# Second layer norm's aggregation delayed by one trip of the batch loop, with padded statistics buffers, and reordered exps, value fills and their waits

A Trainium2 kernel in raw Bass, reviewed for correctness before it was run.

## The reference

~~~python
import numpy as np
import jax
import jax.numpy as jnp
def _softmax(x, axis=-1):
    return jax.nn.softmax(x, axis=axis)
def _gelu(x):
    return jax.nn.gelu(x, approximate=True)
def _silu(x):
    return jax.nn.silu(x)
def _sigmoid(x):
    return jax.nn.sigmoid(x)
def _layernorm(x, axis=-1, eps=1e-05):
    m = jnp.mean(x, axis=axis, keepdims=True)
    v = jnp.var(x, axis=axis, keepdims=True)
    return (x - m) / jnp.sqrt(v + eps)
def _scatter_add(tgt, idx, src, axis=0):
    return tgt.at[idx].add(src)
def _segment_sum(src, seg, n):
    return jax.ops.segment_sum(src, seg, n)
kernel_name = 'mk_seq_preln_d1_jaxref_r8_4eab13'
def setup_inputs(seed: int=0):
    np.random.seed(seed)
    _w = jnp.asarray
    def _L0_attn_setup():
        import jax, jax.numpy as jnp
        import numpy as np
        EMBED_DIM = 128
        BLOCK_SIZE = 256
        key = jax.random.key(seed)
        kx, kk, kq, kv = jax.random.split(key, 4)
        s = 1.0 / np.sqrt(EMBED_DIM)
        x = jax.random.normal(kx, (4, BLOCK_SIZE, EMBED_DIM), dtype=jnp.float32)
        Wk = jax.random.uniform(kk, (EMBED_DIM, EMBED_DIM), jnp.float32, -s, s)
        Wq = jax.random.uniform(kq, (EMBED_DIM, EMBED_DIM), jnp.float32, -s, s)
        Wv = jax.random.uniform(kv, (EMBED_DIM, EMBED_DIM), jnp.float32, -s, s)
        return {'x': x, 'Wk': Wk, 'Wq': Wq, 'Wv': Wv}
    _L0_attn_in = _L0_attn_setup()
    def _L0_ffn_setup():
        import jax, jax.numpy as jnp
        import numpy as np
        B, S, DIM = (2, 256, 128)
        HID = 256
        E, NSH, TOPK = (8, 2, 2)
        def _ffn(x, w1, w2, w3):
            return jax.nn.silu(x @ w1.T) * (x @ w3.T) @ w2.T
        key = jax.random.key(seed)
        ks = jax.random.split(key, 8)
        sc = 0.02
        return {'x': jax.random.normal(ks[0], (B, S, DIM), jnp.float32), 'router_w': jax.random.normal(ks[1], (E, DIM), jnp.float32) * sc, 'expert_bias': jnp.zeros((E,), jnp.float32), 'w1': jax.random.normal(ks[2], (E, HID, DIM), jnp.float32) * sc, 'w3': jax.random.normal(ks[3], (E, HID, DIM), jnp.float32) * sc, 'w2': jax.random.normal(ks[4], (E, DIM, HID), jnp.float32) * sc, 'sw1': jax.random.normal(ks[5], (NSH, HID, DIM), jnp.float32) * sc, 'sw3': jax.random.normal(ks[6], (NSH, HID, DIM), jnp.float32) * sc, 'sw2': jax.random.normal(ks[7], (NSH, DIM, HID), jnp.float32) * sc}
    _L0_ffn_in = _L0_ffn_setup()
    _d = {'L0_attn_x': _L0_attn_in['x'], 'L0_attn_Wk': _L0_attn_in['Wk'], 'L0_attn_Wq': _L0_attn_in['Wq'], 'L0_attn_Wv': _L0_attn_in['Wv'], 'L0_ffn_router_w': _L0_ffn_in['router_w'], 'L0_ffn_expert_bias': _L0_ffn_in['expert_bias'], 'L0_ffn_w1': _L0_ffn_in['w1'], 'L0_ffn_w3': _L0_ffn_in['w3'], 'L0_ffn_w2': _L0_ffn_in['w2'], 'L0_ffn_sw1': _L0_ffn_in['sw1'], 'L0_ffn_sw3': _L0_ffn_in['sw3'], 'L0_ffn_sw2': _L0_ffn_in['sw2']}
    _x0 = _d['L0_attn_x']
    _d['L0_attn_x'] = jax.random.normal(jax.random.fold_in(jax.random.key(seed), 1), (4, 1024, 128), dtype=_x0.dtype)
    del _x0
    return _d
def reference(L0_attn_x, L0_attn_Wk, L0_attn_Wq, L0_attn_Wv, L0_ffn_router_w, L0_ffn_expert_bias, L0_ffn_w1, L0_ffn_w3, L0_ffn_w2, L0_ffn_sw1, L0_ffn_sw3, L0_ffn_sw2):
    def _L0_attn_ref(x, Wk, Wq, Wv):
        import jax, jax.numpy as jnp
        import numpy as np
        EMBED_DIM = 128
        BLOCK_SIZE = 256
        B, T, C = x.shape
        K = jnp.einsum('btc,kc->btk', x, Wk)
        Q = jnp.einsum('btc,kc->btk', x, Wq)
        V = jnp.einsum('btc,kc->btk', x, Wv)
        scores = jnp.einsum('bqc,bkc->bqk', Q, K) / jnp.sqrt(jnp.float32(C))
        causal = jnp.tril(jnp.ones((T, T), dtype=bool))
        scores = jnp.where(causal, scores, -jnp.inf)
        weights = jax.nn.softmax(scores, axis=-1)
        out = jnp.einsum('bqk,bkc->bqc', weights, V)
        return out
    def _L0_ffn_ref(x, router_w, expert_bias, w1, w3, w2, sw1, sw3, sw2):
        import jax, jax.numpy as jnp
        import numpy as np
        B, S, DIM = (2, 256, 128)
        HID = 256
        E, NSH, TOPK = (8, 2, 2)
        def _ffn(x, w1, w2, w3):
            return jax.nn.silu(x @ w1.T) * (x @ w3.T) @ w2.T
        bs, sl, d = x.shape
        xf = x.reshape(-1, d)
        shared = jnp.zeros_like(xf)
        for i in range(sw1.shape[0]):
            shared = shared + _ffn(xf, sw1[i], sw2[i], sw3[i])
        logits = xf @ router_w.T + expert_bias
        rw, sel = jax.lax.top_k(logits, TOPK)
        rw = jax.nn.softmax(rw.astype(jnp.float32), axis=-1).astype(x.dtype)
        onehot = jax.nn.one_hot(sel, E, dtype=x.dtype)
        combine = jnp.einsum('tk,tke->te', rw, onehot)
        def body(acc, ew):
            e1, e3, e2, cw = ew
            acc = acc + cw[:, None] * _ffn(xf, e1, e2, e3)
            return (acc, None)
        out, _ = jax.lax.scan(body, jnp.zeros_like(xf), (w1, w3, w2, combine.T))
        out = out + shared
        return out.reshape(bs, sl, -1)
    x = L0_attn_x
    x = x + _L0_attn_ref(_layernorm(x, axis=-1), L0_attn_Wk, L0_attn_Wq, L0_attn_Wv)
    x = x + _L0_ffn_ref(_layernorm(x, axis=-1), L0_ffn_router_w, L0_ffn_expert_bias, L0_ffn_w1, L0_ffn_w3, L0_ffn_w2, L0_ffn_sw1, L0_ffn_sw3, L0_ffn_sw2)
    return x
_drawn_inputs = setup_inputs
def setup_inputs(seed=0):
    import zlib
    import numpy as np
    out = dict(_drawn_inputs(seed))
    spreads = {'L0_ffn_expert_bias': (0.0, 0.8)}
    factors = {'L0_ffn_router_w': 8.0,
     'L0_ffn_w1': 8.0,
     'L0_ffn_w3': 8.0,
     'L0_ffn_w2': 8.0,
     'L0_ffn_sw1': 4.847,
     'L0_ffn_sw3': 4.826,
     'L0_ffn_sw2': 4.836}
    for name, (base, spread) in spreads.items():
        noise = np.random.default_rng([zlib.crc32(name.encode()), seed]).standard_normal(out[name].shape)
        drawn = base * np.exp(spread * noise) if base else spread * noise
        out[name] = jnp.asarray(drawn.astype(out[name].dtype))
    for name, factor in factors.items():
        out[name] = (out[name] * factor).astype(out[name].dtype)
    return out
~~~

## The kernel before

This version passed the check below.

Parts that the change does not touch are left out, as marked.

~~~python
from contextlib import ExitStack
import concourse.bass as bass
from concourse import mybir
F32 = mybir.dt.float32
F32R = mybir.dt.float32r
BF16 = mybir.dt.bfloat16
I32 = mybir.dt.int32
U32 = mybir.dt.uint32
ALU = mybir.AluOpType
ACT = mybir.ActivationFunctionType
AXX = mybir.AxisListType.X
P = 128
CREDIT = 3
EPS = 1e-5
MASKED = -3.0e38
def done(n):
    return n + 1 + CREDIT
class Chain:
    def __init__(self, eng, sem, per):
        self.eng, self.sem, self.per = eng, sem, per
    def start(self, n):
        self.base, self.k = CREDIT + n * self.per, 0
    def inc(self, ins):
        self.k += 1
        ins.then_inc(self.sem, 1)
    def link(self, ins):
        self.inc(ins)
        self.wait()
    def wait(self):
        self.eng.wait_ge(self.sem, self.base + self.k)
    def end(self):
        self.wait()
        assert self.k == self.per, self.k
def build(nc, x, wk, wq, wv, router_w, expert_bias, w1, w3, w2, sw1, sw3, sw2, out, xbuf, ybuf):
    B, T, C = x.shape
    E, HID, _ = w1.shape
    NSH = sw1.shape[0]
    NX = NSH + E
    NTOK = B * T
    NT = NTOK // P
    TB = T // P
    KTOP = 2
    REGION = NTOK + P
    ROW = C + 2
    SLOTS = 4 * -(-((KTOP * NTOK + E * (P - 1)) // P) // 4)
    PAIRS = SLOTS // 2
    SPARE = SLOTS - KTOP * NTOK // P
    GT = 4
    NG = NT // GT
    WCOLS = 2 * HID + HID // P * C
    WBLK = WCOLS // P
    SCALE = float(C) ** -0.5
# ... lines 53 to 55 left out
    with ExitStack() as ctx:
        def sb(name, shape, dt=F32):
            return ctx.enter_context(nc.sbuf_tensor(name, shape, dt))
        def sem(name):
            return ctx.enter_context(nc.semaphore(name))
# ... lines 61 to 67 left out
        SM = 3 * C
# ... lines 69 to 87 left out
        yT_hi = sb("yT_hi", [P, T], F32R)
        yT_lo = sb("yT_lo", [P, T], F32R)
        v_hi = sb("v_hi", [P, T], F32R)
        v_lo = sb("v_lo", [P, T], F32R)
        prob = [sb(f"prob{n}", [P, T]) for n in range(2)]
        pT_hi = [sb(f"pT_hi{n}", [P, T], F32R) for n in range(2)]
        pT_lo = [sb(f"pT_lo{n}", [P, T], F32R) for n in range(2)]
        nmax = sb("nmax", [P, TB])
        rsum = sb("rsum", [P, TB])
        rinv = sb("rinv", [P, TB])
        stats2 = sb("stats2", [P, TB, 6])
        mv2 = sb("mv2", [P, TB, 2])
        veps2 = sb("veps2", [P, NT])
        mean2 = sb("mean2", [P, NT])
        rstd2 = sb("rstd2", [P, NT])
        shift2 = sb("shift2", [P, NT])
        xrow = [[sb(f"xrow{k}{n}", [P, GT, ROW]) for n in range(2)] for k in range(KTOP)]
        x2T_hi = [sb(f"x2T_hi{n}", [P, GT * P], F32R) for n in range(2)]
        x2T_lo = [sb(f"x2T_lo{n}", [P, GT * P], F32R) for n in range(2)]
        logitT = sb("logitT", [E, GT * P])
        logit = sb("logit", [P, GT, E])
        top = sb("top", [P, GT, 8])
        topi = sb("topi", [P, GT, 8], U32)
        topf = sb("topf", [P, KTOP, GT])
        hot = sb("hot", [P, KTOP, GT, E])
        hot_b = sb("hot_b", [P, GT, E], BF16)
        gap = sb("gap", [P, GT])
# ... lines 115 to 147 left out
        NC = 8
        CT = NT // NC
        RING = 4
# ... lines 151 to 154 left out
        ps = ctx.enter_context(nc.psum_tensor("ps", [P, 8 * 512], F32))
# ... lines 156 to 159 left out
        WHALF = WCOLS // 2
        def w_halves(a, b, j):
            return a[:, bass.ds(NSH + 2 * b + j // 2, 1), j % 2 * WHALF:(j % 2 + 1) * WHALF].rearrange("p o c -> p (o c)")
        ORDER = [n // 2 if n % 2 == 0 else TB - 1 - n // 2 for n in range(TB)]
# ... lines 164 to 168 left out
        FILL_BANK = (7, 1, 7, 1, 4, 5)
        CH = [sum(len(chunks(m)) for m in range(k)) for k in range(TB)]
        NCH = CH[-1] + len(chunks(TB - 1))
# ... lines 172 to 174 left out
            eng.sem_inc(S["passed"], 1)
        s_x0 = sem("s_x0")
        s_x1 = sem("s_x1")
        s_small = sem("s_small")
        s_raw = [sem(f"s_raw{n}") for n in range(2)]
        s_pad0 = sem("s_pad0")
        s_rows = [sem(f"s_rows{n}") for n in range(2)]
        s_padw = sem("s_padw")
        s_xg = [sem(f"s_xg{n}") for n in range(4)]
        s_yw = [sem(f"s_yw{n}") for n in range(4)]
        s_yb = [sem(f"s_yb{n}") for n in range(NC)]
        s_out = [sem(f"s_out{n}") for n in range(2)]
        names = ("c_fin row1 wfT wfhi wflo c_const c_norm2 c_yid c_st1 rinv c_st2 c_rt1 c_rt2 c_tab c_tab2 tabr c_cnt c_n2 zeroed padpos pow1 pow2 passed const wT whi wlo smT smhi smlo st1 norm1 score nmax prob pT pThi pTlo pv x2 "
                 "fill fhi flo st2 norm2 shift2 t2 t2hi t2lo lt lthi r3 rt1 rk rt2 tanh rows_sent "
                 "gu silu mul hhi hlo yT yThi back addb tab tx xhi xlo emeta eh esilu emul eth ehhi ehlo ey eyout "
                 "ysent yall fin0 fin").split()
        S = {n: sem("s_" + n) for n in names}
        block = ctx.enter_context(nc.Block())
        def credit(eng, *which):
            for n in which:
                eng.sem_inc(S[n], CREDIT)
        @block.sync
        def _(sp):
            sp.dma_start(x_all[:, 0:TB, :], x_rows[:, 0:TB, :]).then_inc(s_x0, 16)
            for n, w in enumerate((wq, wk, wv)):
                sp.dma_start(wqkv[:, n, :], w).then_inc(s_small, 16)
            sp.wait_ge(S["zeroed"], 1)
            sp.dma_start(rw_raw[0:E, :], router_w).then_inc(s_small, 16)
            sp.dma_start(bias_col[:], expert_bias.rearrange("(e o) -> e o", o=1)).then_inc(s_small, 16)
# ... lines 204 to 208 left out
            for n in range(NSH):
                load_expert(n, sw1[n:n + 1], sw3[n:n + 1], sw2[n:n + 1])
            sp.dma_start(x_all[:, TB:NT, :], x_rows[:, TB:NT, :]).then_inc(s_x1, 16)
            with sp.Fori(0, B) as b:
                for k in range(2):
                    sp.wait_ge(S["wT"], done(k))
                    sp.wait_ge(S["wfT"], done(4 * b + 2 * k - 3))
                    e = bass.ds(2 * b + k, 1)
                    load_expert(k, w1[e, :, :], w3[e, :, :], w2[e, :, :])
            sp.wait_ge(S["const"], 1)
            for n in range(8):
                r = E * REGION + n * P
                sp.dma_start(xbuf[r:r + P, :], padrow[:]).then_inc(s_pad0, 16)
            sp.wait_ge(s_pad0, 8 * 16)
            sp.wait_ge(S["padpos"], 1)
            for e in range(E):
                r = sp.value_load(padpos[0:1, e:e + 1], min_val=0, max_val=E * REGION - P)
                sp.dma_start(xbuf[bass.ds(r, P), :], padrow[:]).then_inc(s_padw, 16)
            sp.wait_ge(s_padw, E * 16)
            sp.wait_ge(S["tabr"], 1)
            first = [sp.value_load(slot_ri[0:1, q:q + 1], min_val=0, max_val=E * REGION + 7 * P) for q in range(4)]
            for par in range(2):
# ... lines 231 to 254 left out
        def _(pl):
            credit(pl, "c_const", "c_norm2", "c_yid", "pow1", "pow2", "ysent", "rows_sent")
            pl.memset(rw_raw[:], 0.0).then_inc(S["zeroed"], 1)
            cc = Chain(pl, S["c_const"], 0)
            cc.start(0)
# ... lines 260 to 262 left out
            for a, pattern, per_part in ((iota_e, [[1, E]], 0), (region0, [[REGION, E]], 0), (iota_s, [[1, SLOTS]], 0), (row_id, [[NTOK, KTOP], [P, NT]], 1)):
                cc.inc(pl.iota(a[:], pattern=pattern, base=0, channel_multiplier=per_part,
                               allow_small_or_imprecise_dtypes=True))
            cc.wait()
            for a in (ident, ident_b):
                cc.inc(pl.affine_select(out=a[:], in_=a[:], compare_op=ALU.not_equal, fill=1.0, base=0,
# ... lines 269 to 271 left out
                                        pattern=[[-1, P]], channel_multiplier=1))
            cc.inc(pl.affine_select(out=lower[:], in_=lower[:], compare_op=ALU.is_ge, fill=0.0, base=0,
                                    pattern=[[1, E], [-1, E]], channel_multiplier=0))
            cc.inc(pl.iota(padrow[:, C:C + 1].bitcast(I32), pattern=[[0, 1]], base=KTOP * NTOK, channel_multiplier=0))
            cc.wait()
            pl.nop().then_inc(S["const"], 1)
            def rstd_1():
                pl.tensor_tensor(rstd[:], veps[:], mhalf[:], ALU.pow).then_inc(S["pow1"], 1)
            def rstd_2(b):
                pl.wait_ge(S["st2"], done(b))
                alone(pl)
                bt = bass.ds(b * TB, TB)
                pl.tensor_tensor(rstd2[:, bt], veps2[:, bt], mhalf[:], ALU.pow).then_inc(S["pow2"], 1)
            pl.wait_ge(S["st1"], done(0))
            rstd_1()
            with pl.Fori(0, B - 1) as b:
                pl.wait_ge(S["st1"], done(b + 1))
                rstd_1()
                rstd_2(b)
            rstd_2(B - 1)
            c2 = Chain(pl, S["c_norm2"], KTOP)
            def row_names(i, off):
                g, par = 2 * i + off, off % 2
                c2.start(g)
                for k in range(KTOP):
                    c2.inc(pl.tensor_copy(xrow[k][par][:, :, C].bitcast(I32), row_id[:, k, bass.ds(g * GT, GT)]))
                c2.end()
            def send(i, off):
                g, par = 2 * i + off, off % 2
                pl.wait_ge(S["row1"], done(KTOP * g + 1))
                pl.wait_ge(S["rt2"], done(g))
                alone(pl)
                for t in range(GT):
                    for k in range(KTOP):
                        pl.indirect_dma_start(
                            out=xbuf, out_offset=bass.IndirectOffsetOnAxis(ap=pos[par][:, k, t:t + 1], axis=0),
                            in_=xrow[k][par][:, t, :], in_offset=None).then_inc(s_rows[par], 16)
            def sent(i, off):
                pl.wait_ge(s_rows[off % 2], (i + off // 2 + 1) * GT * KTOP * 16)
# ... lines 311 to 351 left out
        def _(act):
            credit(act, "c_n2", "norm2", "row1", "wfhi", "whi", "smhi", "prob", "pThi", "fhi", "t2hi", "lthi", "tanh", "silu", "hhi", "yThi",
                   "xhi", "esilu", "ehhi")
            for n, factor in enumerate((1.0, SCALE, 1.0)):
                act.wait_ge(S["smT"], done(0))
                act.activation(sm_hi[:, n * C:(n + 1) * C], bank(7, C, n * C), ACT.Copy, scale=factor).then_inc(S["smhi"], 1)
            for n in range(NSH):
                act.wait_ge(S["wT"], done(n))
                act.activation(w_hi[:, n, :], bank(2 + 2 * n, WCOLS), ACT.Copy).then_inc(S["whi"], 1)
            def wf_hi(b, j):
                act.wait_ge(S["wfT"], done(4 * b + j))
                alone(act)
                act.activation(w_halves(w_hi, b, j), bank(7, WHALF), ACT.Copy).then_inc(S["wfhi"], 1)
            def fill_hi(b, f):
                act.wait_ge(S["fill"], done(6 * b + f))
                dst = (xT_hi, yT_hi, v_hi)[f // 2]
                if f < 4:
                    act.wait_ge(S["score"], done(TB * b - 1))
                else:
                    act.wait_ge(S["pv"], done(TB * b - 1))
                act.activation(dst[:, f % 2 * 512:f % 2 * 512 + 512], bank(FILL_BANK[f]), ACT.Copy).then_inc(S["fhi"], 1)
            def exp(b, k):
                i, n = ORDER[k], TB * b + k
                act.wait_ge(S["nmax"], done(n))
                act.wait_ge(S["pT"], done(NCH * b + (CH[k - 1] if k else 0) - 1))
                act.wait_ge(S["rinv"], done(n - 2))
                act.activation(prob[k % 2][:, 0:(i + 1) * P], bank(2 * (k % 2), (i + 1) * P), ACT.Exp,
                               bias=nmax[:, i:i + 1], accum_out=rsum[:, i:i + 1]).then_inc(S["prob"], 1)
            def pT_split(b, k, h):
                bk, j0, j1 = chunks(k)[h]
                act.wait_ge(S["pT"], done(NCH * b + CH[k] + h))
                act.wait_ge(S["pv"], done(TB * b + k - 2))
                act.activation(pT_hi[k % 2][:, j0 * P:j1 * P], bank(bk, (j1 - j0) * P), ACT.Copy).then_inc(S["pThi"], 1)
            c_n2 = Chain(act, S["c_n2"], GT)
            def normalise2(i, off):
# ... lines 387 to 389 left out
                    n = bass.ds(g * GT + t, 1)
                    c_n2.inc(act.activation(xn[:, par * GT + t, :], tile_of(x_all, g * GT + t), ACT.Identity,
                                            bias=shift2[:, n], scale=rstd2[:, n]))
                c_n2.end()
                act.nop().then_inc(S["norm2"], 1)
            def t2_hi(i, off, bk=6):
                g = 2 * i + off
                act.wait_ge(S["t2"], done(g))
                act.activation(x2T_hi[off % 2][:], bank(bk), ACT.Copy).then_inc(S["t2hi"], 1)
            def first_exps(b):
                exp(b, 0)
                fill_hi(b, 4)
                fill_hi(b, 5)
                exp(b, 1)
            def batch_act(b, more):
                pT_split(b, 0, 0)
                wf_hi(b, 0)
                for k in range(2, TB):
                    for h in range(len(chunks(k - 1))):
                        pT_split(b, k - 1, h)
                    if k == 3:
                        wf_hi(b, k - 1)
                    exp(b, k)
                    if k == 2 or k == 4:
                        wf_hi(b, k - 1)
                    if not more and k == 5:
# ... lines 416 to 437 left out
            def rows(i, off):
# ... lines 439 to 441 left out
                for k in range(KTOP):
                    act.activation(xrow[k][par][:, :, 0:C], xn[:, par * GT:(par + 1) * GT, :], ACT.Copy).then_inc(S["row1"], 1)
            def lt_bias(i, off):
                g = 2 * i + off
# ... lines 446 to 458 left out
            def weights(g):
                act.wait_ge(S["rt1"], done(g))
                act.activation(gapt[:], gap[:], ACT.Tanh, scale=0.5).then_inc(S["tanh"], 1)
            def shared_copy(i, off):
# ... lines 463 to 529 left out
                e_step(i, 1)
                e_step(i, 2)
            L = PAIRS // 2 - 1
            e_step(L - 1, 1)
            e_step(L, 0, x=False)
            e_step(L, 1, x=False, h=False)
            for n in range(NC):
                act.wait_ge(S["fin"], done(n))
                t = slice(n * CT, (n + 1) * CT)
                act.dma_start(out_rows[:, t, :], x_all[:, t, :]).then_inc(s_out[n % 2], 16)
        @block.vector
        def _(ve):
            credit(ve, "norm1", "c_st1", "rinv", "c_st2", "c_rt1", "c_rt2", "c_tab", "c_tab2", "c_cnt", "c_fin", "wflo", "wlo", "smlo", "st1", "nmax", "pTlo", "x2", "flo", "st2", "t2lo", "rt1", "rt2",
                   "mul", "hlo", "addb", "xlo", "emeta", "emul", "ehlo", "eyout", "fin")
            c1 = Chain(ve, S["c_st1"], 2 * TB)
            def stats1(b, first, last):
                if first == 0:
                    c1.start(b)
                for t in range(first, last):
                    c1.inc(ve.bn_stats(stats[:, t, :], tile_of(x_all, b * TB + t)))
            def aggr1(b):
                c1.wait()
                alone(ve)
                for t in range(TB):
                    c1.inc(ve.bn_aggr(mv[:, t, :], stats[:, t, :]))
                c1.end()
                ve.tensor_scalar(veps[:], mv[:, :, 1], EPS, None, ALU.add).then_inc(S["st1"], 1)
            def normalise(b, first, last):
                if first == 0:
                    ve.wait_ge(S["pow1"], done(b))
                    ve.wait_ge(S["fill"], done(6 * b - 2))
                for t in range(first, last):
                    ve.tensor_scalar(xn[:, t, :], tile_of(x_all, b * TB + t), mv[:, t, 0:1], rstd[:, t:t + 1],
                                     ALU.subtract, ALU.mult).then_inc(S["norm1"], 1)
            ve.wait_ge(s_x0, 16)
            stats1(0, 0, TB)
            aggr1(0)
            ve.wait_ge(S["smhi"], done(2))
            for n, factor in enumerate((1.0, SCALE, 1.0)):
                c = slice(n * C, (n + 1) * C)
                ve.scalar_tensor_tensor(out=sm_lo[:, c], in0=bank(7, C, n * C), scalar=factor, in1=sm_hi[:, c].bitcast(F32),
                                        op0=ALU.mult, op1=ALU.subtract).then_inc(S["smlo"], 1)
            normalise(0, 0, TB)
            def shared_lo(n):
                ve.wait_ge(S["whi"], done(n))
                ve.tensor_tensor(w_lo[:, n, :], bank(2 + 2 * n, WCOLS), w_hi[:, n, :].bitcast(F32), ALU.subtract).then_inc(S["wlo"], 1)
            def wf_lo(b, j):
                ve.wait_ge(S["wfhi"], done(4 * b + j))
                ve.tensor_tensor(w_halves(w_lo, b, j), bank(7, WHALF), w_halves(w_hi, b, j).bitcast(F32),
                                 ALU.subtract).then_inc(S["wflo"], 1)
            def fill_lo(b, f):
                src_hi = (xT_hi, yT_hi, v_hi)[f // 2]
                dst = (xT_lo, yT_lo, v_lo)[f // 2]
                ve.wait_ge(S["fhi"], done(6 * b + f))
                c = slice(f % 2 * 512, f % 2 * 512 + 512)
                ve.tensor_tensor(dst[:, c], bank(FILL_BANK[f]), src_hi[:, c].bitcast(F32), ALU.subtract).then_inc(S["flo"], 1)
            def invert(b, k):
                i = ORDER[k]
                ve.reciprocal(rinv[:, i:i + 1], rsum[:, i:i + 1]).then_inc(S["rinv"], 1)
            def row_max(b, k):
                i, n = ORDER[k], TB * b + k
                ve.wait_ge(S["score"], done(n))
                ve.wait_ge(S["prob"], done(n - 2))
                ve.tensor_reduce(nmax[:, i:i + 1], bank(2 * (k % 2), (i + 1) * P), AXX, ALU.max,
                                 negate=True).then_inc(S["nmax"], 1)
            def pT_rest(b, k, h):
                bk, j0, j1 = chunks(k)[h]
                ve.wait_ge(S["pThi"], done(NCH * b + CH[k] + h))
                ve.tensor_tensor(pT_lo[k % 2][:, j0 * P:j1 * P], bank(bk, (j1 - j0) * P),
                                 pT_hi[k % 2][:, j0 * P:j1 * P].bitcast(F32), ALU.subtract).then_inc(S["pTlo"], 1)
            def add_attn(b, k):
                i, n = ORDER[k], TB * b + k
                ve.wait_ge(S["pv"], done(n))
                ve.wait_ge(S["rinv"], done(n))
                xt = tile_of(x_all, TB * b + i)
                ve.scalar_tensor_tensor(out=xt, in0=bank(6, P), scalar=rinv[:, i:i + 1], in1=xt,
                                        op0=ALU.mult, op1=ALU.add).then_inc(S["x2"], 1)
            c_x2 = Chain(ve, S["c_st2"], 2 * TB)
            def stats_2(b, k):
                ve.wait_ge(S["x2"], done(TB * b + k))
                alone(ve)
                c_x2.inc(ve.bn_stats(stats2[:, ORDER[k], :], tile_of(x_all, TB * b + ORDER[k])))
            def aggr_2(b):
                c_x2.wait()
                ve.wait_ge(S["c_st2"], c_x2.base + TB)
                alone(ve)
                for t in range(TB):
                    c_x2.inc(ve.bn_aggr(mv2[:, t, :], stats2[:, t, :]))
                c_x2.end()
                bt = bass.ds(TB * b, TB)
                ve.tensor_copy(mean2[:, bt], mv2[:, :, 0])
                ve.tensor_scalar(veps2[:, bt], mv2[:, :, 1], EPS, None, ALU.add).then_inc(S["st2"], 1)
            def shift_2(first, last):
                ve.wait_ge(S["pow2"], done(last // TB - 1))
                t = slice(first, last)
                ve.scalar_tensor_tensor(out=shift2[:, t], in0=mean2[:, t], scalar=-1.0, in1=rstd2[:, t], op0=ALU.mult,
                                        op1=ALU.mult).then_inc(S["shift2"], 1)
            def t2_lo(i, off, bk=6):
                g = 2 * i + off
                ve.wait_ge(S["t2hi"], done(g))
                ve.tensor_tensor(x2T_lo[off % 2][:], bank(bk), x2T_hi[off % 2][:].bitcast(F32),
                                 ALU.subtract).then_inc(S["t2lo"], 1)
            def batch_dve(b, more):
                c_x2.start(b)
                for k in range(1, TB):
                    if k >= 2:
                        row_max(b, k)
                    for h in range(len(chunks(k - 1))):
                        pT_rest(b, k - 1, h)
                    invert(b, k - 1)
                    if k >= 2:
                        add_attn(b, k - 2)
                    if k <= 4:
                        wf_lo(b, k - 1)
                    if k >= 3:
                        stats_2(b, k - 3)
                    if more and k <= 3:
                        stats1(b + 1, 3 * (k - 1), min(3 * k, TB))
                    if more and k == 4:
                        aggr1(b + 1)
                    if more and 5 <= k <= 7:
                        normalise(b + 1, 3 * (k - 5), min(3 * (k - 4), TB))
                    if not more and k == 3:
                        shift_2(0, (B - 1) * TB)
                if more:
                    fill_lo(b + 1, 0)
                else:
                    t2_lo(0, 0, 7)
                pT_rest(b, TB - 1, 0)
                if more:
                    fill_lo(b + 1, 1)
                pT_rest(b, TB - 1, 1)
                invert(b, TB - 1)
                add_attn(b, TB - 2)
                if more:
                    fill_lo(b + 1, 2)
                    fill_lo(b + 1, 3)
                    row_max(b + 1, 0)
                add_attn(b, TB - 1)
                if more:
                    row_max(b + 1, 1)
                    fill_lo(b + 1, 4)
                    fill_lo(b + 1, 5)
                stats_2(b, TB - 3)
                stats_2(b, TB - 2)
                stats_2(b, TB - 1)
                aggr_2(b)
            for f in range(4):
                fill_lo(0, f)
                if f % 2:
                    shared_lo(f // 2)
            row_max(0, 0)
            row_max(0, 1)
            fill_lo(0, 4)
            fill_lo(0, 5)
            ve.wait_ge(s_x1, 16)
            with ve.Fori(0, B - 1) as b:
                batch_dve(b, True)
            batch_dve(B - 1, False)
            c_rt1 = Chain(ve, S["c_rt1"], 2 * GT + 3)
            c_rt2 = Chain(ve, S["c_rt2"], 8)
            def route1(i, off):
                g = 2 * i + off
                c_rt1.start(g)
                ve.wait_ge(S["r3"], done(g))
                alone(ve)
                for t in range(GT):
                    c_rt1.inc(ve.max(top[:, t, :], bank(7, E, t * E)))
                c_rt1.wait()
                alone(ve)
                for t in range(GT):
                    c_rt1.inc(ve.max_index(topi[:, t, :], top[:, t, :], bank(7, E, t * E)))
                c_rt1.wait()
                c_rt1.link(ve.tensor_copy(topf[:], topi[:, :, 0:KTOP].rearrange("p t k -> p k t")))
                c_rt1.inc(ve.tensor_tensor(hot[:], iota_e[:].unsqueeze(1).unsqueeze(1).broadcast_to([P, KTOP, GT, E]),
                                           topf[:].unsqueeze(3).broadcast_to([P, KTOP, GT, E]), ALU.is_equal))
                c_rt1.inc(ve.tensor_tensor(gap[:], top[:, :, 0], top[:, :, 1], ALU.subtract))
                c_rt1.end()
                ve.tensor_tensor(hot_b[:], hot[:, 0], hot[:, 1], ALU.add).then_inc(S["rt1"], 1)
            def route2(i, off):
                g, par = 2 * i + off, off % 2
# ... lines 711 to 723 left out
                c_rt2.end()
                ve.nop().then_inc(S["rt2"], 1)
            def unit_mul(g, u):
                n = 4 * g + u
# ... lines 728 to 745 left out
            def ended():
                c_tab.wait()
                c_tab.inc(ve.tensor_tensor(past[:], iota_s[:].unsqueeze(2).broadcast_to([1, SLOTS, E]),
                                           t8[2][:].unsqueeze(1).broadcast_to([1, SLOTS, E]), ALU.is_ge))
            def slot_rows():
                c = c_tab
                c.wait()
                c.link(ve.tensor_tensor(past2[:], past[:], t8[0][:].unsqueeze(1).broadcast_to([1, SLOTS, E]), ALU.mult))
                c.link(ve.tensor_reduce(slot_t[:], past2[:], AXX, ALU.add))
                ve.scalar_tensor_tensor(out=slot_ri[:], in0=iota_s[:], scalar=float(P), in1=slot_t[:],
                                        op0=ALU.mult, op1=ALU.add).then_inc(S["tabr"], 1)
            def step_tables():
                c = Chain(ve, S["c_tab2"], 7)
# ... lines 759 to 771 left out
            def add_shared(i, off):
                g = 2 * i + off
                ve.wait_ge(S["back"], done(g))
                xg4 = x_all[:, bass.ds(g * GT, GT), :]
                ve.tensor_tensor(xg4, xg4, bank(5).rearrange("p (t c) -> p t c", c=C), ALU.add).then_inc(S["addb"], 1)
            def shared_dve(i, off, route):
                g = 2 * i + off
                if not route:
                    ve.tensor_copy(padpos[:], count[0:1, :]).then_inc(S["padpos"], 1)
                unit_mul(g, 2)
                if route:
# ... lines 783 to 835 left out
            def y_out(i, off):
# ... lines 837 to 840 left out
                for k in range(2):
                    ve.tensor_scalar(yrow[2 * par + k][:], bank(6, P, k * P),
                                     meta[:, bass.ds(2 * p + k, 1), 1], None, ALU.mult).then_inc(S["eyout"], 1)
            def e_step(i, off, x=True, h=True, y=True):
                if x:
# ... lines 846 to 858 left out
            L = PAIRS // 2 - 1
# ... lines 860 to 865 left out
            for n in range(NC):
                ve.wait_ge(s_yb[n], 2 * 16)
                xc = x_all[:, n * CT:(n + 1) * CT, :]
                c_fin.link(ve.tensor_tensor(xc, xc, yb[0][n % RING], ALU.add))
                ve.tensor_tensor(xc, xc, yb[1][n % RING], ALU.add).then_inc(S["fin"], 1)
        @block.tensor
        def _(pe):
            credit(pe, "wfT", "wT", "smT", "score", "pT", "pv", "fill", "t2", "lt", "r3", "rk", "gu", "yT", "back",
                   "tx", "eh", "eth", "ey")
            def product(dst, a_hi, a_lo, b_hi, b_lo, start=True, stop=True):
                pe.matmul(dst, a_lo, b_hi, start=start, stop=False)
                pe.matmul(dst, a_hi, b_lo, start=False, stop=False)
                return pe.matmul(dst, a_hi, b_hi, start=False, stop=stop)
            pe.wait_ge(S["const"], 1)
            pe.wait_ge(s_small, 5 * 16)
            pe.transpose(bank(7, P), wqkv[:, 2, :], ident[:])
            pe.matmul(bank(7, P, P), wqkv[:, 0, :], wqkv[:, 1, :], start=True, stop=True)
            pe.transpose(bank(7, P, 2 * P), rw_raw[:], ident[:]).then_inc(S["smT"], 1)
            wv_hi, wv_lo = sm_hi[:, 0:C], sm_lo[:, 0:C]
            m_hi, m_lo = sm_hi[:, C:2 * C], sm_lo[:, C:2 * C]
            r_hi, r_lo = sm_hi[:, 2 * C:SM], sm_lo[:, 2 * C:SM]
            for n in range(NSH):
                pe.wait_ge(s_raw[n], 3 * 16)
                for j in range(WBLK):
                    last = pe.transpose(bank(2 + 2 * n, P, j * P), raw[n][:, j, :], ident[:])
                last.then_inc(S["wT"], 1)
            def wf_transpose(b, j):
                pe.wait_ge(s_raw[j // 2], (b + 2) * 3 * 16)
                pe.wait_ge(S["wflo"], done(4 * b + j - 1))
                for m in range(3):
                    last = pe.transpose(bank(7, P, m * P), raw[j // 2][:, j % 2 * 3 + m, :], ident[:])
                last.then_inc(S["wfT"], 1)
            def fill(b, f):
                dst = bank(FILL_BANK[f])
                if f < 4:
                    pe.wait_ge(S["flo"], done(6 * b + f - (3 if f < 2 else 2)))
                else:
                    pe.wait_ge(S["pTlo"], done(NCH * b - 1))
                if f < 2:
                    pe.wait_ge(S["norm1"], done(TB * b + 4 * f + 3))
                    for j in range(4):
                        last = pe.transpose(dst[:, j * P:(j + 1) * P], xn[:, 4 * f + j, :], ident[:])
# ... lines 908 to 914 left out
                last.then_inc(S["fill"], 1)
            def score(b, k):
                i, n = ORDER[k], TB * b + k
                pe.wait_ge(S["prob"], done(n - 2))
                if k < 2:
                    pe.wait_ge(S["flo"], done(6 * b + 2 + k))
                q = slice(i * P, (i + 1) * P)
                width = (i + 1) * P
                base = 2 * (k % 2)
                for c0 in range(0, width, 512):
                    c1 = min(c0 + 512, width)
                    product(bank(base, c1 - c0, c0), yT_hi[:, q], yT_lo[:, q], xT_hi[:, c0:c1], xT_lo[:, c0:c1],
                            stop=c1 < width)
                pe.matmul(bank(base, P, i * P), ident_b[:], mask_b[:], start=False, stop=True).then_inc(S["score"], 1)
            def p_transpose(b, k, h):
                bk, j0, j1 = chunks(k)[h]
                if h == 0:
                    pe.wait_ge(S["prob"], done(TB * b + k))
                pe.wait_ge(S["pTlo"], done(NCH * b + CH[k] + h - 3))
                for j in range(j0, j1):
                    last = pe.transpose(bank(bk, P, (j - j0) * P), prob[k % 2][:, j * P:(j + 1) * P], ident[:])
                last.then_inc(S["pT"], 1)
            def pv(b, k, h):
                bk, j0, j1 = chunks(k)[h]
                i = ORDER[k]
                pe.wait_ge(S["pTlo"], done(NCH * b + CH[k] + h))
                if h == 0:
                    pe.wait_ge(S["x2"], done(TB * b + k - 1))
                for j in range(j0, j1):
                    c = slice(j * P, (j + 1) * P)
                    last = product(bank(6, P), pT_hi[k % 2][:, c], pT_lo[k % 2][:, c], v_hi[:, c], v_lo[:, c],
                                   start=j == 0, stop=j == i)
                if j1 == i + 1:
                    last.then_inc(S["pv"], 1)
            def t2(i, off, bk=6):
                g, par = 2 * i + off, off % 2
                pe.wait_ge(S["norm2"], done(g))
                pe.wait_ge(S["lthi"], done(g - 1))
                for t in range(GT):
                    last = pe.transpose(bank(bk, P, t * P), xn[:, par * GT + t, :], ident[:])
                last.then_inc(S["t2"], 1)
            def batch_pe(b, more):
                for k in range(TB):
                    score(b, k)
                    if k == 1:
                        fill(b, 4)
                        fill(b, 5)
                    if k == 2:
                        pe.wait_ge(S["flo"], done(6 * b + 5))
                    if k == TB - 1:
                        pe.wait_ge(S["wflo"], done(4 * b + 3))
                        if more:
                            fill(b + 1, 0)
                        else:
                            t2(0, 0, 7)
                    if k >= 1:
                        for h in range(len(chunks(k - 1))):
                            p_transpose(b, k - 1, h)
                    if 1 <= k <= 4:
                        wf_transpose(b, k - 1)
                    if k >= 2:
# ... lines 976 to 978 left out
                if more:
                    pe.wait_ge(S["pTlo"], done(NCH * b + CH[TB - 2]))
                    fill(b + 1, 1)
                p_transpose(b, TB - 1, 1)
# ... lines 983 to 987 left out
                pv(b, TB - 1, 1)
            pe.wait_ge(S["smlo"], done(2))
            for f in range(4):
                fill(0, f)
            pe.wait_ge(S["wlo"], done(NSH - 1))
            with pe.Fori(0, B - 1) as b:
                batch_pe(b, True)
            batch_pe(B - 1, False)
            def logits_T(i, off):
                g = 2 * i + off
                pe.wait_ge(S["t2lo"], done(g))
                product(bank(6), r_hi, r_lo, x2T_hi[off % 2][:], x2T_lo[off % 2][:]).then_inc(S["lt"], 1)
            def logits(i, off):
                g = 2 * i + off
                pe.wait_ge(S["lthi"], done(g))
                pe.wait_ge(S["rt2"], done(g - 1))
                alone(pe)
                for t in range(GT):
                    last = pe.transpose(bank(7, E, t * E), logitT[:, t * P:(t + 1) * P], ident[0:E, 0:E])
                last.then_inc(S["r3"], 1)
            def ranks(i, off):
                g = 2 * i + off
                pe.wait_ge(S["rt1"], done(g))
                pe.wait_ge(S["rt2"], done(g - 1))
                hot2 = hot_b[:].rearrange("p t e -> p (t e)")
                pe.matmul(bank(7, GT * E, 64), upper_b[:], hot2, start=True, stop=False)
# ... lines 1014 to 1041 left out
            def shared_pe(i, off, route):
# ... lines 1043 to 1057 left out
                shared_back(i, off)
            pe.wait_ge(S["x2"], done(NT - 1))
            logits_T(0, 0)
            unit_up(0, 0, 0)
# ... lines 1062 to 1130 left out
            L = PAIRS // 2 - 1
# ... lines 1132 to 1138 left out
INPUTS = ["L0_attn_x", "L0_attn_Wk", "L0_attn_Wq", "L0_attn_Wv", "L0_ffn_router_w", "L0_ffn_expert_bias",
          "L0_ffn_w1", "L0_ffn_w3", "L0_ffn_w2", "L0_ffn_sw1", "L0_ffn_sw3", "L0_ffn_sw2"]
def kernel(**inputs):
# ... lines 1142 to 1146 left out
    for name in INPUTS:
        a = np.ascontiguousarray(inputs[name])
        arrays[name] = a
        args.append(nc.dram_tensor(name, a.shape, mybir.dt.from_np(a.dtype), kind="ExternalInput").ap())
    shape = arrays["L0_attn_x"].shape
    tokens, experts = shape[0] * shape[1], arrays["L0_ffn_w1"].shape[0]
    out = nc.dram_tensor("out", shape, F32, kind="ExternalOutput").ap()
    xbuf = nc.dram_tensor("xbuf", (experts * (tokens + P) + 8 * P, shape[2] + 2), F32).ap()
    ybuf = nc.dram_tensor("ybuf", (2 * tokens, shape[2]), F32).ap()
# ... lines 1156 to 1159 left out
~~~

## The change

The change software-pipelines the second layer norm. Each trip of the batch loop aggregates the previous batch's `bn_stats` at `k == 2`, so the tail of a batch no longer stalls on `bn_aggr`. The buffers `veps2`, `mean2` and `rstd2` gain one leading block of TB columns, so trip 0 writes a dummy block and trip B, after the loop, finishes the last batch; `stats2` is cleared first so that trip 0 has defined input. It also lets the second exp of a batch start before the last value half is evacuated, and replaces one broad PE wait with a wait per bank in `p_transpose`.

~~~diff
--- before.py
+++ after.py
@@ -96,11 +96,14 @@
         rsum = sb("rsum", [P, TB])
         rinv = sb("rinv", [P, TB])
         stats2 = sb("stats2", [P, TB, 6])
         mv2 = sb("mv2", [P, TB, 2])
-        veps2 = sb("veps2", [P, NT])
-        mean2 = sb("mean2", [P, NT])
-        rstd2 = sb("rstd2", [P, NT])
+        veps2_p = sb("veps2_p", [P, TB + NT])
+        veps2 = veps2_p[:, TB:]
+        mean2_p = sb("mean2_p", [P, TB + NT])
+        mean2 = mean2_p[:, TB:]
+        rstd2_p = sb("rstd2_p", [P, TB + NT])
+        rstd2 = rstd2_p[:, TB:]
         shift2 = sb("shift2", [P, NT])
         xrow = [[sb(f"xrow{k}{n}", [P, GT, ROW]) for n in range(2)] for k in range(KTOP)]
         x2T_hi = [sb(f"x2T_hi{n}", [P, GT * P], F32R) for n in range(2)]
         x2T_lo = [sb(f"x2T_lo{n}", [P, GT * P], F32R) for n in range(2)]
@@ -183,9 +186,9 @@
         s_xg = [sem(f"s_xg{n}") for n in range(4)]
         s_yw = [sem(f"s_yw{n}") for n in range(4)]
         s_yb = [sem(f"s_yb{n}") for n in range(NC)]
         s_out = [sem(f"s_out{n}") for n in range(2)]
-        names = ("c_fin row1 wfT wfhi wflo c_const c_norm2 c_yid c_st1 rinv c_st2 c_rt1 c_rt2 c_tab c_tab2 tabr c_cnt c_n2 zeroed padpos pow1 pow2 passed const wT whi wlo smT smhi smlo st1 norm1 score nmax prob pT pThi pTlo pv x2 "
+        names = ("c_fin row1 wfT wfhi wflo c_const c_norm2 c_yid c_st1 rinv c_st2 c_agg c_rt1 c_rt2 c_tab c_tab2 tabr c_cnt c_n2 zeroed zero2 padpos pow1 pow2 passed const wT whi wlo smT smhi smlo st1 norm1 score nmax prob pT pThi pTlo pv x2 "
                  "fill fhi flo st2 norm2 shift2 t2 t2hi t2lo lt lthi r3 rt1 rk rt2 tanh rows_sent "
                  "gu silu mul hhi hlo yT yThi back addb tab tx xhi xlo emeta eh esilu emul eth ehhi ehlo ey eyout "
                  "ysent yall fin0 fin").split()
         S = {n: sem("s_" + n) for n in names}
@@ -280,16 +283,17 @@
             def rstd_2(b):
                 pl.wait_ge(S["st2"], done(b))
                 alone(pl)
                 bt = bass.ds(b * TB, TB)
-                pl.tensor_tensor(rstd2[:, bt], veps2[:, bt], mhalf[:], ALU.pow).then_inc(S["pow2"], 1)
+                pl.tensor_tensor(rstd2_p[:, bt], veps2_p[:, bt], mhalf[:], ALU.pow).then_inc(S["pow2"], 1)
             pl.wait_ge(S["st1"], done(0))
             rstd_1()
             with pl.Fori(0, B - 1) as b:
+                rstd_2(b)
                 pl.wait_ge(S["st1"], done(b + 1))
                 rstd_1()
-                rstd_2(b)
             rstd_2(B - 1)
+            rstd_2(B)
             c2 = Chain(pl, S["c_norm2"], KTOP)
             def row_names(i, off):
                 g, par = 2 * i + off, off % 2
                 c2.start(g)
@@ -398,10 +402,10 @@
                 act.activation(x2T_hi[off % 2][:], bank(bk), ACT.Copy).then_inc(S["t2hi"], 1)
             def first_exps(b):
                 exp(b, 0)
                 fill_hi(b, 4)
+                exp(b, 1)
                 fill_hi(b, 5)
-                exp(b, 1)
             def batch_act(b, more):
                 pT_split(b, 0, 0)
                 wf_hi(b, 0)
                 for k in range(2, TB):
@@ -538,9 +542,9 @@
                 t = slice(n * CT, (n + 1) * CT)
                 act.dma_start(out_rows[:, t, :], x_all[:, t, :]).then_inc(s_out[n % 2], 16)
         @block.vector
         def _(ve):
-            credit(ve, "norm1", "c_st1", "rinv", "c_st2", "c_rt1", "c_rt2", "c_tab", "c_tab2", "c_cnt", "c_fin", "wflo", "wlo", "smlo", "st1", "nmax", "pTlo", "x2", "flo", "st2", "t2lo", "rt1", "rt2",
+            credit(ve, "norm1", "c_st1", "rinv", "c_st2", "c_agg", "c_rt1", "c_rt2", "c_tab", "c_tab2", "c_cnt", "c_fin", "wflo", "wlo", "smlo", "st1", "nmax", "pTlo", "x2", "flo", "st2", "t2lo", "rt1", "rt2",
                    "mul", "hlo", "addb", "xlo", "emeta", "emul", "ehlo", "eyout", "fin")
             c1 = Chain(ve, S["c_st1"], 2 * TB)
             def stats1(b, first, last):
                 if first == 0:
@@ -560,8 +564,9 @@
                     ve.wait_ge(S["fill"], done(6 * b - 2))
                 for t in range(first, last):
                     ve.tensor_scalar(xn[:, t, :], tile_of(x_all, b * TB + t), mv[:, t, 0:1], rstd[:, t:t + 1],
                                      ALU.subtract, ALU.mult).then_inc(S["norm1"], 1)
+            ve.memset(stats2[:], 0.0).then_inc(S["zero2"], 1)
             ve.wait_ge(s_x0, 16)
             stats1(0, 0, TB)
             aggr1(0)
             ve.wait_ge(S["smhi"], done(2))
@@ -603,25 +608,26 @@
                 ve.wait_ge(S["rinv"], done(n))
                 xt = tile_of(x_all, TB * b + i)
                 ve.scalar_tensor_tensor(out=xt, in0=bank(6, P), scalar=rinv[:, i:i + 1], in1=xt,
                                         op0=ALU.mult, op1=ALU.add).then_inc(S["x2"], 1)
-            c_x2 = Chain(ve, S["c_st2"], 2 * TB)
+            c_x2 = Chain(ve, S["c_st2"], TB)
+            c_agg = Chain(ve, S["c_agg"], TB)
             def stats_2(b, k):
                 ve.wait_ge(S["x2"], done(TB * b + k))
                 alone(ve)
                 c_x2.inc(ve.bn_stats(stats2[:, ORDER[k], :], tile_of(x_all, TB * b + ORDER[k])))
             def aggr_2(b):
-                c_x2.wait()
-                ve.wait_ge(S["c_st2"], c_x2.base + TB)
+                c_agg.start(b)
+                ve.wait_ge(S["st2"], done(b - 1))
                 alone(ve)
                 for t in range(TB):
-                    c_x2.inc(ve.bn_aggr(mv2[:, t, :], stats2[:, t, :]))
-                c_x2.end()
+                    c_agg.inc(ve.bn_aggr(mv2[:, t, :], stats2[:, t, :]))
+                c_agg.end()
                 bt = bass.ds(TB * b, TB)
-                ve.tensor_copy(mean2[:, bt], mv2[:, :, 0])
-                ve.tensor_scalar(veps2[:, bt], mv2[:, :, 1], EPS, None, ALU.add).then_inc(S["st2"], 1)
+                ve.tensor_copy(mean2_p[:, bt], mv2[:, :, 0])
+                ve.tensor_scalar(veps2_p[:, bt], mv2[:, :, 1], EPS, None, ALU.add).then_inc(S["st2"], 1)
             def shift_2(first, last):
-                ve.wait_ge(S["pow2"], done(last // TB - 1))
+                ve.wait_ge(S["pow2"], done(last // TB))
                 t = slice(first, last)
                 ve.scalar_tensor_tensor(out=shift2[:, t], in0=mean2[:, t], scalar=-1.0, in1=rstd2[:, t], op0=ALU.mult,
                                         op1=ALU.mult).then_inc(S["shift2"], 1)
             def t2_lo(i, off, bk=6):
@@ -642,8 +648,13 @@
                     if k <= 4:
                         wf_lo(b, k - 1)
                     if k >= 3:
                         stats_2(b, k - 3)
+                    if k == 2:
+                        c_x2.wait()
+                        aggr_2(b)
+                    if k == 2:
+                        c_x2.start(b)
                     if more and k <= 3:
                         stats1(b + 1, 3 * (k - 1), min(3 * k, TB))
                     if more and k == 4:
                         aggr1(b + 1)
@@ -665,16 +676,14 @@
                     fill_lo(b + 1, 2)
                     fill_lo(b + 1, 3)
                     row_max(b + 1, 0)
                 add_attn(b, TB - 1)
+                for k in range(TB - 3, TB):
+                    stats_2(b, k)
                 if more:
                     row_max(b + 1, 1)
                     fill_lo(b + 1, 4)
                     fill_lo(b + 1, 5)
-                stats_2(b, TB - 3)
-                stats_2(b, TB - 2)
-                stats_2(b, TB - 1)
-                aggr_2(b)
             for f in range(4):
                 fill_lo(0, f)
                 if f % 2:
                     shared_lo(f // 2)
@@ -682,11 +691,14 @@
             row_max(0, 1)
             fill_lo(0, 4)
             fill_lo(0, 5)
             ve.wait_ge(s_x1, 16)
+            ve.wait_ge(S["zero2"], 1)
             with ve.Fori(0, B - 1) as b:
                 batch_dve(b, True)
             batch_dve(B - 1, False)
+            c_x2.wait()
+            aggr_2(B)
             c_rt1 = Chain(ve, S["c_rt1"], 2 * GT + 3)
             c_rt2 = Chain(ve, S["c_rt2"], 8)
             def route1(i, off):
                 g = 2 * i + off
@@ -929,8 +941,10 @@
             def p_transpose(b, k, h):
                 bk, j0, j1 = chunks(k)[h]
                 if h == 0:
                     pe.wait_ge(S["prob"], done(TB * b + k))
+                if k == 1:
+                    pe.wait_ge(S["flo"], done(6 * b + 4 + h))
                 pe.wait_ge(S["pTlo"], done(NCH * b + CH[k] + h - 3))
                 for j in range(j0, j1):
                     last = pe.transpose(bank(bk, P, (j - j0) * P), prob[k % 2][:, j * P:(j + 1) * P], ident[:])
                 last.then_inc(S["pT"], 1)
@@ -958,10 +972,8 @@
                     score(b, k)
                     if k == 1:
                         fill(b, 4)
                         fill(b, 5)
-                    if k == 2:
-                        pe.wait_ge(S["flo"], done(6 * b + 5))
                     if k == TB - 1:
                         pe.wait_ge(S["wflo"], done(4 * b + 3))
                         if more:
                             fill(b + 1, 0)
~~~

## The check

The check is the build for the chip, then a run in the instruction-level simulator with its race detector on. The run must end, and the outputs must be finite and agree with the reference within bounds. The ways it can end:

A. it passes
B. a data race: two accesses to the same memory (SBUF, PSUM or DRAM) that nothing orders, a PSUM bank conflict among them
C. a semaphore race: a wait that different increments can meet, or an increment or clear that is not ordered with a wait and can change what the wait sees
D. deadlock or hang: instructions wait on each other for ever, whether the build finds the cycle, the simulator stops, or the run times out
E. NaN or inf turns up in an output or on the way
F. wrong values: finite, but they differ from the reference by more than the check allows
G. a read of memory that was never written or still holds another tile's data, or an access out of bounds
H. the build refuses the kernel: no space, an operand or instruction that the hardware rules do not allow, or a check of the builder such as low-precision accumulation
I. the chip stops the program with an error

## The review, before the run

Sizes: B=4, TB=8, NT=32, CREDIT=3, so `done(n)` is n+4. `ORDER` gives widths 1,8,2,7,3,6,4,5 tiles, and 12 chunks per batch.

**c_st2.** `batch_dve` still opens with `c_x2.start(b)`, so `base` exists at the first `c_x2.wait()`. At `k == 2` that wait asks for 3+8b, which is every `bn_stats` of earlier trips. `stats_2` then runs five times for k=3..7 and three times in the tail, 8 in all, equal to `per`. After the loop `c_x2.wait()` asks for 3+24+8. Safe.

**c_agg and st2.** Both are credited. `c_agg` has 8 increments a trip and `end()` asserts 8. The wait `done(b - 1)` on `st2` is b+3, met by the credit in trip 0 and by the previous aggregation afterwards. It also orders the rewrite of `mv2` behind its readers. `st2` is raised B+1=5 times.

**stats2.** Its rewrite starts at `k == 3`, after `c_agg.end()` has waited for the `bn_aggr` reads. The memset is ordered by `zero2`, which has no credit and is waited at 1.

**Padded buffers.** Trip b writes columns 8b..8b+7 of 40, and the views start at column 8, so trip b holds batch b-1. `rstd_2(B)` ends exactly at column 40. `shift_2(0, 24)` waits for `pow2` at `done(3)`, that is `rstd_2(0..3)`, which fill view columns 0..23. A call ending at NT waits `done(4)`, the last power.

**GpSimd order.** `rstd_2(b)` now precedes the wait on `st1` at `done(b + 1)`. Vector raises `st2` at `k == 2` and `st1` at `k == 4`, so the orders agree. `normalise` at `k == 5` needs `pow1`, which follows. No cycle.

**ACT and DVE order.** `exp(b, 1)` needs `nmax` from `row_max(b, 1)`, which Vector issues before `fill_lo(b, 4)` and `fill_lo(b, 5)`. `row_max` waits only on `score` and `prob`. `fill_hi(b, 5)` follows and releases `fill_lo(b, 5)`. The three `stats_2` calls need only `x2`. No cycle.

**PE banks 4 and 5.** Fills 4 and 5 go to banks 4 and 5. The body of `chunks` is not shown. The wait on chunk `CH[TB - 2]` before fill 1 puts even k in bank 1, so k=1 uses 4 and 5. With h=0 in bank 4 and h=1 in bank 5, waiting `flo` at `done(6 * b + 4 + h)` covers each bank. Both waits precede the first `pv`, which needs `v_hi` and `v_lo`. A swapped order would be a race; that is a small residual risk.

**Space and semaphores.** There are 96 more bytes per partition and two more semaphores. No refusal is expected.

**Trip 0 numerics, the least trusted place.** Nothing has been measured when `aggr_2(0)` runs, so `bn_aggr` reads the result of `ve.memset(stats2[:], 0.0)`. The call `ve.bn_aggr(mv2[:, t, :], stats2[:, t, :])` is given no element count, yet it returns a mean and a variance. The count must therefore be among the six numbers `bn_stats` leaves per tile.

Zeros say that no elements were seen. The weighted mean is then 0/0 and so is the variance. `mv2` becomes NaN, EPS does not repair it, and the NaN passes to `mean2_p[:, 0:8]`, `veps2_p[:, 0:8]` and, through `pow`, `rstd2_p[:, 0:8]`. The pad is never read by `shift_2` or `normalise2`, so the output would stay right.

Whether this fails depends on two things: whether the simulator's `bn_aggr` guards a zero count, and whether it refuses NaN in intermediates. The kernel's finite `MASKED = -3.0e38`, in place of minus infinity, suggests that intermediates must be finite. Seeding with a real `bn_stats` or a nonzero count would avoid the question.

A 0.31, B 0.05, C 0.02, D 0.04, E 0.51, F 0.02, G 0.02, H 0.02, I 0.01

Forecast: E

## The result

The version produced NaN or inf.

~~~text
NonfiniteError: mv2 has 1024 nan elements, 100%
~~~

## The repair

A later version passed the same check. Against the failing version:

~~~diff
--- before.py
+++ after.py
@@ -559,19 +559,19 @@
                 c1.end()
                 ve.tensor_scalar(veps[:], mv[:, :, 1], EPS, None, ALU.add).then_inc(S["st1"], 1)
             def normalise(b, first, last):
                 if first == 0:
                     ve.wait_ge(S["pow1"], done(b))
                     ve.wait_ge(S["fill"], done(6 * b - 2))
                 for t in range(first, last):
                     ve.tensor_scalar(xn[:, t, :], tile_of(x_all, b * TB + t), mv[:, t, 0:1], rstd[:, t:t + 1],
                                      ALU.subtract, ALU.mult).then_inc(S["norm1"], 1)
-            ve.memset(stats2[:], 0.0).then_inc(S["zero2"], 1)
+            ve.memset(stats2[:], 1.0).then_inc(S["zero2"], 1)
             ve.wait_ge(s_x0, 16)
             stats1(0, 0, TB)
             aggr1(0)
             ve.wait_ge(S["smhi"], done(2))
             for n, factor in enumerate((1.0, SCALE, 1.0)):
                 c = slice(n * C, (n + 1) * C)
                 ve.scalar_tensor_tensor(out=sm_lo[:, c], in0=bank(7, C, n * C), scalar=factor, in1=sm_hi[:, c].bitcast(F32),
                                         op0=ALU.mult, op1=ALU.subtract).then_inc(S["smlo"], 1)
             normalise(0, 0, TB)
@@ -646,20 +646,18 @@
                     if k >= 2:
                         add_attn(b, k - 2)
                     if k <= 4:
                         wf_lo(b, k - 1)
                     if k >= 3:
                         stats_2(b, k - 3)
                     if k == 2:
                         c_x2.wait()
                         aggr_2(b)
-                    if k == 2:
-                        c_x2.start(b)
                     if more and k <= 3:
                         stats1(b + 1, 3 * (k - 1), min(3 * k, TB))
                     if more and k == 4:
                         aggr1(b + 1)
                     if more and 5 <= k <= 7:
                         normalise(b + 1, 3 * (k - 5), min(3 * (k - 4), TB))
                     if not more and k == 3:
                         shift_2(0, (B - 1) * TB)
                 if more:
~~~

## Which parts matter

Each of these was run through the same check:

- only the part of the repair at lines 568 to 568 (from `ve.memset(stats2[:], 0.0).then_inc(S["zero2"], 1)`) of the failing version: passed the check
- only the part of the repair at lines 655 to 656 (from `if k == 2:`) of the failing version: produced NaN or inf, as before

## Why

**The fault.** The change aggregates each batch one trip late, so in trip 0 `aggr_2(0)` has no batch behind it. Its input is the seed `ve.memset(stats2[:], 0.0).then_inc(S["zero2"], 1)`.

The order on Vector is as follows. The memset runs before the loop. In trip 0, `batch_dve` reaches `if k == 2:` and calls `aggr_2(b)`. The first `stats_2` of that trip comes under `if k >= 3:`, one step of `k` later. So all eight `ve.bn_aggr(mv2[:, t, :], stats2[:, t, :])` read only zeros.

`bn_aggr` receives no element count as an argument, so it presumably takes its weights from the six stored numbers of each tile. With zeros the total weight is then 0, and a mean or a variance divided by it is 0 divided by 0, which is NaN. In trip 1 the eight `bn_stats` of trip 0 have replaced the seed, so only trip 0 is affected.

**The message.** `mv2` is `[P, TB, 2]`, or 128 × 8 × 2 = 2048 elements. One `bn_aggr` writes 128 × 2 = 256. The reported 1024 is 128 × 8, the size of `mv2[:, :, 0]` or of `mv2[:, :, 1]`.

That fits a check of an operand being read. The first such reader in code order is `ve.tensor_copy(mean2_p[:, bt], mv2[:, :, 0])`. The next is the `ve.tensor_scalar` that adds `EPS`. The message does not say which of the two it was, nor does it name the trip.

**What the NaN would have touched.** Trip 0 writes columns 0 to 7 of `mean2_p`, `veps2_p` and `rstd2_p`. The views used afterwards start at column `TB`, which is 8, so by the printed code this block feeds no output. The failure is a non-finite intermediate in discarded data.

**The repair.** Only the changed memset matters: `ve.memset(stats2[:], 1.0).then_inc(S["zero2"], 1)`. Run by itself, that line passed the check. With ones, any count among the six numbers is nonzero, the division is defined, and the sum with `EPS` and the power stay finite.

It removes the NaN where it arises and does not hide it from the check. The values are still dummies and are still thrown away. Initialising the buffer was right; zero was the wrong dummy for this operation.

**What has nothing to do with it.** The repair also deletes the second `c_x2.start(b)` under `if k == 2:`. That part alone produced NaN or inf as before.

The deleted call was redundant. `batch_dve` already opens with `c_x2.start(b)` for the same `b`, and no `c_x2.inc` runs between the two calls, because `stats_2` starts at `k >= 3`. The second call therefore sets the same `base` and sets `k` to 0 again.

**Not settled.** The layout of the six numbers is not shown. The runs establish that zeros fail and ones pass. That a count sits among the six is inferred from the call and from those two results. Skipping the aggregation in trip 0, or seeding with a real `bn_stats`, was not run.

## On a chip

By the printed code only the checker objects: the dummy block lies in columns 0 to 7, `rstd_2(0)` turns the dummy block of `veps2_p` into the dummy block of `rstd2_p`, the other later reads of these buffers start at column 8 or later, and `mv2` is overwritten in the next trip. What `bn_aggr` itself gives for zero counts on a chip is stated by nothing shown.

## The review in hindsight

The review was right in letter and in mechanism. The deciding step was to ask what `aggr_2(0)` reads before any `bn_stats` for the second norm has run, and then to note that `bn_aggr` is given no element count: "The weighted mean is then 0/0 and so is the variance." It also saw that the pad never reaches the output, so it chose E and not F, and its suggestion of a nonzero count is in effect what the repair does.

Two points were weak. The support it drew from the finite `MASKED` constant was thin, since a finite mask can have other reasons, and it was not needed: the review treated it as open whether NaN in intermediates is refused, although ending E in the check's list already names NaN or inf "in an output or on the way".

It also counted `c_st2` from the `c_x2.start(b)` at the top of `batch_dve` and never mentioned the second one at `k == 2`. That call is harmless only because no `c_x2.inc` comes before it in the trip, and a line should have said so.

## What to carry to other kernels

When a loop is pipelined by one trip, work out what the first trip computes from its seeded buffers, even if its result is thrown away. Initialised does not mean valid: zeros in a record that carries a count or weight can become 0/0, as the runs here indicate for `bn_aggr`. Choose a seed for which every operation in the dummy trip is finite. Compare the element count in a non-finite report with the sizes of the operand views to narrow down the instruction.
